# A change to a kernel

A Trainium2 kernel in raw Bass. Each change is traced through the code before it is run; then its result is given, and at the end why.

## The inputs

From the reference program:

~~~python
kernel_name = 'mk_gnn_ffn_d2_gnn_r16_b7a4e7'
~~~

The reference program's inputs, by name, type and shape:

~~~text
x: float32 [6250, 256]
src: int32 [100000]
dst: int32 [100000]
edge_attr_64: float32 [100000, 64]
L0_gnn_W_fc: float32 [256, 256]
L0_gnn_W_e: float32 [64, 256]
L0_gnn_attn_h: float32 [8, 32]
L0_gnn_attn_e: float32 [8, 32]
L0_gnn_attn_t: float32 [8, 32]
L0_gnn_bias: float32 [8, 32]
L0_ffn_sW1: float32 [256, 256]
L0_ffn_sb1: float32 [256]
L0_ffn_sW2: float32 [256, 128]
L0_ffn_sb2: float32 [128]
L0_ffn_sW3: float32 [128, 256]
L0_ffn_sb3: float32 [256]
L0_ffn_eW1: float32 [4, 256, 128]
L0_ffn_eb1: float32 [4, 128]
L0_ffn_eW2: float32 [4, 128, 64]
L0_ffn_eb2: float32 [4, 64]
L0_ffn_eW3: float32 [4, 64, 256]
L0_ffn_eb3: float32 [4, 256]
L0_ffn_gW: float32 [256, 4]
L0_ffn_gb: float32 [4]
L1_gnn_W_src: float32 [256, 256]
L1_gnn_gamma: float32 [256]
L1_gnn_beta: float32 [256]
L1_ffn_router_w: float32 [32, 256]
L1_ffn_router_b: float32 [32]
L1_ffn_W1: float32 [32, 256, 64]
L1_ffn_b1: float32 [32, 64]
L1_ffn_W2: float32 [32, 64, 256]
L1_ffn_b2: float32 [32, 256]
~~~

## The kernel

This version passes the check below. Parts that the changes do not touch are left out, as marked.

~~~python
from contextlib import ExitStack, contextmanager
import concourse.bass as bass
from concourse import mybir
fp32 = mybir.dt.float32
bf16 = mybir.dt.bfloat16
i32 = mybir.dt.int32
u32 = mybir.dt.uint32
ALU = mybir.AluOpType
ACT = mybir.ActivationFunctionType
AX = mybir.AxisListType
P = 125
N, E, D = 6250, 100000, 256
NT = N // P
EP = 128
ES = 784
# ... lines 16 to 18 left out
KD = D // 128
# ... lines 20 to 24 left out
NR = N + 2 + EP
QB = 112
UT = 16
TL = (N + NE * 127) // 128
# ... lines 29 to 31 left out
LOW = -1.0e30
# ... lines 33 to 35 left out
ds = bass.ds
PARTS = (slice(0, 112), slice(112, P))
def hold(eng, sem, value, pace):
    eng.wait_ge(sem, value)
    eng.sem_inc(pace, 1)
def rotate(eng, n, slots, first, rest):
    first(0, 0, 0)
    loops = (n - 2) // slots
    with eng.Fori(0, loops) as i:
# ... lines 45 to 48 left out
def alternate(eng, n, first, rest):
    first(0, 0)
    with eng.Fori(0, (n - 1) // 2) as i:
# ... lines 52 to 54 left out
def program(nc, x, src, dst, edge_attr, W_fc, W_e, attn_h, attn_e, attn_t, bias, sW1, sb1, sW2, sb2, sW3, sb3,
# ... lines 56 to 59 left out
    FT = dram("ft_rows", (N, D + H0))
    ETD = dram("et_rows", (N, H0))
# ... lines 62 to 65 left out
    RSUMD = dram("sums_by_rank", (N, D))
    XND = dram("normed_rows", (N, D))
    SORTD = dram("rows_by_expert", (TL * 128, PW))
    with ctx:
        def sb(stack, name, shape, dt=fp32):
            return stack.enter_context(nc.sbuf_tensor(name, shape, dt))
# ... lines 72 to 77 left out
        def gather_sem(name):
            return ctx.enter_context(nc.semaphore(name))
# ... lines 80 to 92 left out
        sem.gather = lambda name, n=1: [gather_sem(f"{name}{k}") for k in range(n)]
        pace = {e: ctx.enter_context(nc.semaphore(f"pace_{e}")) for e in ("pe", "act", "dve", "pool", "sp")}
# ... lines 95 to 98 left out
        iota = sb(ctx, "iota", [128, 128])
# ... lines 100 to 107 left out
        RELT = sb(ctx, "RELT", [EP, ES])
        BASEI = sb(ctx, "BASEI", [1, ES], i32)
        def xt(i):
            return X[:, ds(i * D, D)]
        with phase(), ExitStack() as s:
            X = sb(s, "X0", [P, NT * D])
            constants(nc, sem, ident, iota, below, ones, epsc)
            embed_nodes(nc, sb, ps, sem, sems, pace, x, W_fc, attn_h, attn_t, X, ST, MEAN, RSTD, ident, epsc, FT, ETD)
        with phase():
            prepare_edges(nc, sb, ps, sem, sems, pace, src, dst, edge_attr, W_e, attn_e, ident, iota, below,
                          ETD, STARTD, PRED, CONTD, RANKD, DEG, RDEG, FIRSTI, RANKI, SRCT, RELT, BASEI)
        with phase(), ExitStack() as s:
            ACC = sb(s, "ACC0", [128, KD * NR])
            attend(nc, sb, ps, sem, sems, pace, FT, PRED, CONTD, ident, iota, SRCT, RELT, BASEI, ACC)
            rank_rows(nc, sb, ps, sem, sems, pace, "a", ident, None, ACC, RSUMD)
        X = sb(ctx, "X", [P, NT * D])
        with phase():
            add_attention(nc, sb, sem, sems, pace, x, RSUMD, RANKI, bias, X, ST)
# ... lines 126 to 128 left out
        with phase(), ExitStack() as s:
# ... lines 130 to 133 left out
            ACC = sb(s, "ACC1", [128, KD * NR])
            sum_segments(nc, sb, ps, sem, sems, pace, "b", XND, iota, SRCT, RELT, BASEI, ACC)
# ... lines 136 to 145 left out
        with phase():
            norm_stats(nc, sb, sem, "d", X, ST, MEAN, RSTD, epsc)
            route_tokens(nc, sb, ps, sem, sems, router_w, router_b, X, MEAN, RSTD, ident, iota, below, ones, PAY, POSI, TE1, TE2)
            expert_tiles(nc, sb, ps, sem, sems, SORTD, PAY, POSI, TE1, TE2, M1, b1, M2, ident, out)
def constants(nc, sem, ident, iota, below, ones, epsc):
    set0 = sem("const_set")
    with nc.Block() as block:
        @block.gpsimd
        def _(pool):
# ... lines 155 to 158 left out
            nc.gpsimd.iota(iota[:, :], pattern=[[1, 128]], base=0, channel_multiplier=0,
# ... lines 160 to 165 left out
def norm_stats(nc, sb, sem, tag, X, ST, MEAN, RSTD, epsc, rows=False):
    stats_done, sd_done = sem(f"stats_done_{tag}"), sem(f"sd_done_{tag}")
    with ExitStack() as s:
        MV = sb(s, f"MV{tag}", [P, NT, 2])
        SD = sb(s, f"SD{tag}", [P, NT])
        with nc.Block() as block:
            @block.vector
            def _(dve):
                if rows:
                    with dve.Fori(0, NT // 10) as g:
# ... lines 176 to 185 left out
            def _(act):
                act.wait_ge(stats_done, 1)
                nc.scalar.activation(SD[:, :], MV[:, :, 1], ACT.Sqrt, bias=epsc[0:P, :]).then_inc(sd_done, 1)
def row_stats(nc, ST, X, i):
    nc.vector.bn_stats(ST[:, ds(i * 6, 6)], X[:, ds(i * D, D)])
def embed_nodes(nc, sb, ps, sem, sems, pace, x, W_fc, attn_h, attn_t, X, ST, MEAN, RSTD, ident, epsc, FT, ETD):
    x_in, w_in = sem("x_in"), sem("w_in")
    with ExitStack() as s:
# ... lines 194 to 230 left out
        with nc.Block() as block:
# ... lines 232 to 241 left out
            def _(pe):
                pe.sem_inc(xn_free, 2)
# ... lines 244 to 249 left out
                def rest(g, k, more):
# ... lines 251 to 253 left out
                    pe.sem_inc(xn_free, 1)
# ... lines 255 to 263 left out
            def _(act):
                act.sem_inc(row_ready, 2)
                def copy(g, k):
                    hold(act, t_ready, g + 1, pace["act"])
                    nc.scalar.activation(xnT[k][:, :], pT[k][:, 0:GT * KD * P], ACT.Copy).then_inc(xT_ready, 1)
                def rest(g, k, more):
# ... lines 270 to 273 left out
                    nc.scalar.activation(row[k][:, 0, :], pF[k][0][0:P, 0:WX], ACT.Copy)
                    nc.scalar.activation(row[k][:, 1, :], pF[k][1][0:P, 0:WX], ACT.Copy).then_inc(row_ready, 1)
                alternate(act, NGR, copy, rest)
            @block.sync
            def _(sp):
                for k in range(2):
                    sp.sem_inc(stored[k], 32)
# ... lines 281 to 287 left out
def prepare_edges(nc, sb, ps, sem, sems, pace, src, dst, edge_attr, W_e, attn_e, ident, iota, below,
                  ETD, STARTD, PRED, CONTD, RANKD, DEG, RDEG, FIRSTI, RANKI, SRCT, RELT, BASEI):
    C = 16
    NCH = ES // C
    with ExitStack() as s:
# ... lines 293 to 297 left out
        with ExitStack() as t:
# ... lines 299 to 316 left out
            with nc.Block() as block:
# ... lines 318 to 341 left out
                def _(dve):
                    nc.vector.memset(DXI[:, 0:1], -1)
                    nc.vector.memset(DXI[:, 1:ES + 1 - EP], N)
                    nc.vector.memset(DXI[:, ES + 1 - EP:ES + 1], N + 1)
# ... lines 346 to 381 left out
            hot, hot_free = sems("hot", 2), sems("hot_free", 2)
            ev = edge_attr[0:EF * ES, :].rearrange("(p j) d -> p (j d)", j=ES)
            el = edge_attr[EF * ES:E, :].rearrange("(o j) d -> o (j d)", o=1)
            with nc.Block() as block:
                @block.sync
                def _(sp):
                    for c in range(NCH):
# ... lines 389 to 394 left out
                        else:
                            sp.sem_inc(e_in[k], 16)
                @block.tensor
                def _(pe):
                    for k in range(2):
                        pe.sem_inc(e_free[k], 1)
                        pe.sem_inc(hot_free[k], 1)
                        pe.sem_inc(sc_free[k], 1)
                    nc.tensor.matmul(pH[0:P, 0:NT], ZB[:, 0:P], ZB[:, 0:NT], start=True, stop=False,
                                     skip_group_check=True)
                    def chunk(g, k):
# ... lines 406 to 411 left out
                        hold(pe, hot[k], g + 1, pace["pe"])
# ... lines 413 to 417 left out
                        pe.sem_inc(e_free[k], 1)
# ... lines 419 to 423 left out
                    with pe.Fori(0, NCH // 2) as g:
# ... lines 425 to 430 left out
                def _(act):
                    def chunk(g, k):
                        hold(act, tr[k], g + 1, pace["act"])
                        nc.scalar.activation(eT[k][:, 0:4 * EP], pE[k][:, 0:4 * EP], ACT.Copy)
                        nc.scalar.activation(eT[k][:, 4 * EP:8 * EP], pX[k][:, 0:4 * EP], ACT.Copy).then_inc(cp[k], 1)
                        hold(act, sc[k], g + 1, pace["act"])
                        nc.scalar.activation(V[:, ds((g * 2 + k) * (C * H0), C * H0)], pS[k][:, 0:C * H0],
                                             ACT.Copy).then_inc(sc_free[k], 1)
                    with act.Fori(0, NCH // 2) as g:
# ... lines 440 to 443 left out
                def _(dve):
                    def chunk(g, k):
                        j = (g * 2 + k) * C
                        hold(dve, hot_free[k], g + 1, pace["dve"])
                        for to, a, w in ((hotA, DA, P), (hotB, DB, NT)):
                            last = nc.vector.tensor_tensor(
                                to[k][:, :, :], iota[:, 0:w].unsqueeze(1).to_broadcast([EP, C, w]),
                                a[:, ds(j, C)].unsqueeze(2).to_broadcast([EP, C, w]), ALU.is_equal)
                        last.then_inc(hot[k], 1)
                    with dve.Fori(0, NCH // 2) as g:
# ... lines 454 to 489 left out
        with ExitStack() as t:
# ... lines 491 to 495 left out
            OFF = sb(t, "OFF", [EP, 1])
# ... lines 497 to 501 left out
            et_in, st = sem.gather("et_loaded")[0], sem.gather("starts")[0]
            in_, c0_in, v_done, out_ = sem("starts_in"), sem.gather("c0_in")[0], sem("parts_done"), sem("parts_out")
# ... lines 504 to 508 left out
            with nc.Block() as block:
                @block.gpsimd
                def _(pool):
                    pool.dma_start(ETS[:, :], ETD.rearrange("(p i) h -> p (i h)", i=NT)).then_inc(et_in, 16)
                    pool.wait_ge(et_in, 16)
                    for i in range(NT):
                        pool.indirect_dma_start(STARTD[:, :], bass.IndirectOffsetOnAxis(ap=FIRSTI[:, i:i + 1], axis=0),
                                                ETS[:, i * H0:(i + 1) * H0], None,
                                                bounds_check=EA - 1, oob_is_err=False).then_inc(st, 16)
                    pool.indirect_dma_start(C0[:, :], None, ETD[:, :],
# ... lines 519 to 544 left out
                def _(dve):
# ... lines 546 to 554 left out
                    nc.vector.tensor_scalar(OFF[:, :], pR[0][:, 0:1], 1.0, None, ALU.subtract)
                    dve.drain()
                    nc.vector.tensor_scalar(RK[:, :], RK[:, :], OFF[:, :], None, ALU.add).then_inc(rk_done, 1)
                    dve.wait_ge(rq_in, 32)
                    nc.vector.tensor_copy(BASEI[:, :], BASEF[:, :])
# ... lines 560 to 564 left out
                    for b in range(ES // QB):
                        dve.wait_ge(rt, b + 1)
                        nc.vector.tensor_copy(RELT[:, b * QB:(b + 1) * QB], pR[b % 2][:, 0:QB]).then_inc(rtc, 1)
# ... lines 568 to 573 left out
def attend(nc, sb, ps, sem, sems, pace, FT, PRED, CONTD, ident, iota, SRCT, RELT, BASEI, ACC):
    NCH = ES // UT
    SL = 3
    HT = UT // 2
    RW = D + H0
    with ExitStack() as s:
        G = [sb(s, f"G{k}", [EP, UT, RW]) for k in range(SL)]
        HOT = [sb(s, f"AHOT{k}", [EP, UT, EP]) for k in range(SL)]
# ... lines 582 to 584 left out
        SC = sb(s, "SCT", [EP, H0, UT])
# ... lines 586 to 599 left out
        R = {n: sb(s, f"R_{n}", [H0, UT]) for n in ("pc", "mn", "d0", "d1", "ta", "tw", "tn", "sb", "sn", "be", "aw", "an")}
# ... lines 601 to 612 left out
        NBK = 4
        pA = [ps(s, f"apA{m}", [128, 512]) for m in range(NBK)]
        MQ, SQ, FQ, GQ, CQ, PQ, WQ = range(7)
        ld, sel, sel2 = sem("parts_in"), sem("sel_set"), sem("sel_T")
        with nc.Block() as block:
# ... lines 618 to 624 left out
            def _(pool):
# ... lines 626 to 641 left out
                nc.gpsimd.iota(BU[:, :], pattern=[[-1, UT]], base=0, channel_multiplier=1,
                               allow_small_or_imprecise_dtypes=True).then_inc(sel2, 1)
            @block.vector
            def _(dve):
# ... lines 646 to 660 left out
                nc.vector.tensor_copy(pL[0:EP, 256:256 + EP], iota[0:EP, 0:EP])
# ... lines 662 to 666 left out
        g_in, pre_in = sem.gather("arows", SL), sems("pre_in", SL)
# ... lines 668 to 673 left out
        hot, hot_free, w_ready = sem("ahot"), sem("ahot_free"), sem("aweighted")
        fc_ready, val_ready = sems("firsts_ready", 2), sems("firsts_done", 2)
        prod, pfree = sems("aprod", NBK), sems("abank_free", NBK)
# ... lines 677 to 681 left out
        with nc.Block() as block:
            @block.gpsimd
            def _(pool):
                for t in range(ES):
# ... lines 686 to 688 left out
                    pool.indirect_dma_start(G[c % SL][:, m, :], None, FT[:, :],
                                            bass.IndirectOffsetOnAxis(ap=SRCT[:, t:t + 1], axis=0)
                                            ).then_inc(g_in[c % SL], 16)
            @block.sync
            def _(sp):
                pv = PRED.rearrange("(t p) h -> p t h", p=EP)
                def load(c, k, i, more=True):
                    hold(sp, pre_free, c + 1, pace["sp"])
                    sp.dma_start(PRE[k][:, :, :], pv[:, ds(c * UT, UT), :]).then_inc(pre_in[k], 16)
                sp.sem_inc(pre_free, SL)
                rotate(sp, NCH, SL, lambda c, k, i: None, load)
            @block.scalar
            def _(act):
                regs = [[act.alloc_register(f"abase{h}_{m}") for m in range(HT)] for h in range(2)]
                acc = ACC[:, :].rearrange("p (c r) -> p c r", c=KD)
                def penalties(c):
                    nc.scalar.activation(CT[:, :], CONTU[:, ds(c * EP, EP + 1)], ACT.Copy)
                    nc.scalar.activation(PEN[:, :], CONTU[:, ds(c * EP, EP + 1)], ACT.Identity, bias=LOWC[:, :],
                                         scale=-LOW).then_inc(pen_ready, 1)
# ... lines 708 to 713 left out
                def first(c, k, i):
                    act.sem_inc(fc_ready[1], 1)
# ... lines 716 to 718 left out
                def finish(h, n):
                    hold(act, val_ready[h], n, pace["act"])
                    for j in range(HT):
                        r = act.snap(regs[h][j], min_val=0, max_val=N + 1)
                        nc.scalar.activation(acc[:, :, ds(r, 1)], VAL[h][:, :, j:j + 1], ACT.Copy)
                def rest(c, k, i, more):
                    steps = {3: exponentials, 9: chain}
                    for h in range(2):
                        act.load(regs[h], BASEI[0:1, ds(c * UT + h * HT, HT)])
                        for j in range(HT):
# ... lines 729 to 732 left out
                            hold(act, prod[b], c * CPB + m // NBK + 1, pace["act"])
                            r = act.snap(regs[h][j], min_val=0, max_val=N + 1)
                            sums = pA[b][:, 0:2 * EP].rearrange("p (c r) -> p c r", c=KD)
                            act.drain()
                            nc.scalar.activation(LC[h][:, :, j:j + 1], acc[:, :, ds(r, 1)], ACT.Copy)
                            nc.scalar.activation(FC[h][:, :, j:j + 1], sums[:, :, 0:1], ACT.Copy)
                            nc.scalar.activation(acc[:, :, ds(r + 1, EP - 1)], sums[:, :, 1:EP], ACT.Copy).then_inc(pfree[b], 1)
                        hold(act, pfree[NBK - 1], c * CPB + (h + 1) * (CPB // 2) + 1, pace["act"])
                        act.sem_inc(fc_ready[h], 1)
# ... lines 742 to 746 left out
                act.load(regs[1], BASEI[0:1, 0:HT])
# ... lines 748 to 750 left out
            def _(pe):
                pe.sem_inc(g_free, SL * WG)
                pe.sem_inc(hot_free, SL)
                for b in range(NBK):
                    pe.sem_inc(pfree[b], 1)
# ... lines 756 to 763 left out
                def own_shares(c):
                    hold(pe, s_ready, c + 1, pace["pe"])
                    nc.tensor.matmul(pQ[:, 128:128 + UT], HSELT[:, :], R["be"][:, :], start=True, stop=True).then_inc(bu_ready, 1)
                def shares_before(c):
                    for n, v in enumerate((R["aw"], R["an"])):
# ... lines 769 to 778 left out
                def rest(c, k, i, more):
                    steps = {0: scores, 8: ends}
                    hold(pe, hot, c * 2 + 2, pace["pe"])
                    for m in range(UT):
# ... lines 783 to 787 left out
                        hold(pe, pfree[b], c * CPB + m // NBK + 1, pace["pe"])
                        for f in range(KD):
                            last = nc.tensor.matmul(pA[b][:, f * EP:(f + 1) * EP], G[k][:, m, f * 128:(f + 1) * 128],
                                                    HOT[k][:, m, :], start=True, stop=True)
                        last.then_inc(prod[b], 1)
                        if m % WB == WB - 1:
                            hold(pe, prod[b], c * CPB + m // NBK + 1, pace["pe"])
                            pe.sem_inc(g_free, 1)
                    pe.sem_inc(hot_free, 1)
# ... lines 797 to 802 left out
            def _(dve):
                def scores(c, k, i):
                    hold(dve, g_in[k], i * (16 * UT) + 16 * UT, pace["dve"])
                    hold(dve, pre_in[k], i * 16 + 16, pace["dve"])
                    nc.vector.tensor_tensor(SC[:, :, :].rearrange("p h m -> p m h"), G[k][:, :, D:RW], PRE[k][:, :, :], ALU.add)
                    dve.drain()
                    dve.sem_inc(pre_free, 1)
                    nc.vector.scalar_tensor_tensor(SC[:, :, :], SC[:, :, :], SLOPE, SC[:, :, :], ALU.mult,
                                                   ALU.max).then_inc(e_ready, 1)
                def onehots(c, k, h):
                    if h == 0:
                        dve.wait_ge(hot_free, c + 1)
                    nc.vector.tensor_tensor(HOT[k][:, h * HT:(h + 1) * HT, :],
                                            pL[0:EP, 256:256 + EP].unsqueeze(1).to_broadcast([EP, HT, EP]),
                                            RELT[:, ds(c * UT + h * HT, HT)].unsqueeze(2).to_broadcast([EP, HT, EP]),
                                            ALU.is_equal).then_inc(hot, 1)
# ... lines 819 to 846 left out
                def joint_maxima(c):
# ... lines 848 to 854 left out
                    nc.vector.tensor_tensor(R["pc"][:, :], ends_of(CQ), MR[:, 0:UT], ALU.add)
                    dve.drain()
                    nc.vector.tensor_tensor(R["mn"][:, :], ends_of(FQ), R["pc"][:, :], ALU.max)
                    nc.vector.tensor_copy(MR[:, 0:1], MR[:, UT:UT + 1])
                    dve.drain()
                    nc.vector.tensor_tensor(XA[:, 0, :], R["pc"][:, :], R["mn"][:, :], ALU.subtract)
                    nc.vector.tensor_tensor(XA[:, 1, :], ends_of(FQ), R["mn"][:, :], ALU.subtract)
# ... lines 862 to 864 left out
                def joint_shares(c):
                    dve.wait_ge(xe_ready, c + 1)
                    nc.vector.tensor_tensor(R["d0"][:, :], XA[:, 0, :], WP[:, 1:UT + 1], ALU.mult)
                    nc.vector.tensor_tensor(R["d1"][:, :], ends_of(SQ), XA[:, 2, :], ALU.mult)
                    nc.vector.tensor_tensor(R["sb"][:, :], ends_of(GQ), XA[:, 1, :], ALU.mult)
                    dve.drain()
                    nc.vector.tensor_tensor_scan(TR[:, 1:UT + 1], R["d0"][:, :], R["d1"][:, :], TR[:, 0:1], ALU.mult, ALU.add)
                    dve.drain()
                    nc.vector.tensor_tensor(R["ta"][:, :], TR[:, 0:UT], XA[:, 0, :], ALU.mult)
                    dve.drain()
                    nc.vector.tensor_tensor(R["sn"][:, :], R["ta"][:, :], R["sb"][:, :], ALU.add)
                    nc.vector.tensor_tensor(R["tw"][:, :], R["ta"][:, :], WP[:, 0:UT], ALU.mult)
                    nc.vector.tensor_copy(TR[:, 0:1], TR[:, UT:UT + 1])
                    dve.drain()
                    nc.vector.reciprocal(R["sn"][:, :], R["sn"][:, :])
                    nc.vector.tensor_tensor(R["tn"][:, :], R["ta"][:, :], R["tw"][:, :], ALU.subtract)
                    nc.vector.tensor_copy(WP[:, 0:1], WP[:, UT:UT + 1])
                    dve.drain()
                    nc.vector.tensor_tensor(R["be"][:, :], R["sb"][:, :], R["sn"][:, :], ALU.mult)
                    nc.vector.tensor_tensor(R["aw"][:, :], R["tw"][:, :], R["sn"][:, :], ALU.mult)
                    nc.vector.tensor_tensor(R["an"][:, :], R["tn"][:, :], R["sn"][:, :], ALU.mult).then_inc(s_ready, 1)
                    nc.vector.tensor_tensor(U["rest"][:, :], U["a"][:, :], U["own"][:, :], ALU.subtract)
                def attention(c):
                    dve.wait_ge(bu_ready, c + 1)
                    nc.vector.tensor_tensor(BU[:, :], pQ[:, 128:128 + UT], MSEL[:, :], ALU.mult)
                    dve.drain()
                    nc.vector.tensor_reduce(BU1[:, :], BU[:, :], AX.X, ALU.add)
                    dve.drain()
                    nc.vector.scalar_tensor_tensor(U["a"][:, :], U["own"][:, :], BU1[:, 0:1], U["rest"][:, :],
                                                   ALU.mult, ALU.add).then_inc(a_ready, 1)
                def weight(c, k, n):
                    if n == 0:
                        dve.wait_ge(at_ready, c + 1)
                    m = n * WB
                    v = G[k][:, m:m + WB, 0:D].rearrange("p m (h d) -> p m h d", d=HD)
                    nc.vector.tensor_tensor(v, v, pV[0:EP, 0:128].rearrange("p (h m) -> p h m", m=UT)[:, :, m:m + WB].rearrange("p h m -> p m h").unsqueeze(3)
                                            .to_broadcast([EP, WB, H0, HD]), ALU.mult).then_inc(w_ready, 1)
                def shares_before(c, k):
                    hold(dve, su_ready, c + 1, pace["dve"])
                    nc.vector.tensor_copy(AL[k][:, :, :, :],
                                          pL[:, 0:2 * KD * UT].rearrange("p (n f m) -> p n f m", f=KD, m=UT))
                def firsts(n, k, h):
                    a = slice(h * HT, (h + 1) * HT)
                    dve.wait_ge(fc_ready[h], n)
                    nc.vector.tensor_tensor(FT1[h][:, :, :], LC[h][:, :, :], AL[k][:, 1, :, a], ALU.mult)
                    dve.drain()
                    nc.vector.tensor_tensor(FT1[h][:, :, :], FT1[h][:, :, :], FC[h][:, :, :], ALU.add)
                    dve.drain()
                    for f in range(KD):
                        last = nc.vector.tensor_tensor_scan(VAL[h][:, f, :], AL[k][:, 0, f, a], FT1[h][:, f, :],
                                                            VAL[1 - h][:, f, HT - 1:HT], ALU.mult, ALU.add)
                    last.then_inc(val_ready[h], 1)
                def first(c, k, i):
                    scores(c, k, i)
                    maxima(c)
                    onehots(c, k, 0)
                    sums(c)
                    joint_maxima(c)
                    onehots(c, k, 1)
                    joint_shares(c)
                    attention(c)
                def rest(c, k, i, more):
                    n, (kn, rn) = c + 1, slots_of(k, i)
                    if more:
                        scores(n, kn, rn)
                    weight(c, k, 0)
                    if more:
                        maxima(n)
                    weight(c, k, 1)
                    if more:
                        onehots(n, kn, 0)
                    shares_before(c, k)
                    firsts(c + 1, (k - 1) % SL, 1)
                    if more:
                        sums(n)
                    weight(c, k, 2)
                    if more:
                        joint_maxima(n)
                    weight(c, k, 3)
                    firsts(c + 1, k, 0)
                    if more:
                        joint_shares(n)
                        onehots(n, kn, 1)
                        attention(n)
                rotate(dve, NCH, SL, first, rest)
# ... lines 950 to 1018 stand in the diff
        col = [sb(s, f"col{tag}{k}", [128, KD * P]) for k in range(K)]
        row = [sb(s, f"rrow{tag}{k}", [P, D]) for k in range(K)]
        pT = [ps(s, f"pRT{tag}{k}", [128, 512]) for k in range(K)]
        W = sb(s, f"RWT{tag}", [128, KD, D])
        w_in = sem(f"rank_w_in_{tag}")
        c_ready, t_ready, r_ready, r_out = (sems(f"col_ready_{tag}", K), sems(f"rank_T_{tag}", K),
                                            sems(f"rrow_ready_{tag}", K), sems(f"rrow_out_{tag}", K))
        with nc.Block() as block:
            @block.scalar
            def _(act):
                v = ACC[:, :].rearrange("p (c r) -> p c r", c=KD)
                for k in range(K):
                    act.sem_inc(t_ready[k], 1)
                with act.Fori(0, NT // K) as g:
                    for k in range(K):
                        hold(act, t_ready[k], g + 1, pace["act"])
                        nc.scalar.activation(col[k][:, :].rearrange("p (c r) -> p c r", c=KD),
                                             v[:, :, ds((g * K + k) * P, P)], ACT.Copy).then_inc(c_ready[k], 1)
            @block.tensor
            def _(pe):
                if weight is not None:
                    pe.wait_ge(w_in, 16)
                with pe.Fori(0, NT // K) as g:
                    for k in range(K):
                        hold(pe, c_ready[k], g + 1, pace["pe"])
                        hold(pe, r_ready[k], g + 1, pace["pe"])
                        for c in range(KD):
                            if weight is None:
                                last = nc.tensor.transpose(pT[k][0:P, c * 128:(c + 1) * 128], col[k][:, c * P:(c + 1) * P],
                                                           ident[:, :])
                            else:
                                last = nc.tensor.matmul(pT[k][0:P, 0:D], col[k][:, c * P:(c + 1) * P], W[:, c, :],
                                                        start=(c == 0), stop=(c == KD - 1))
                        last.then_inc(t_ready[k], 1)
            @block.vector
            def _(dve):
                for k in range(K):
                    dve.sem_inc(r_ready[k], 1)
                with dve.Fori(0, NT // K) as g:
                    for k in range(K):
                        hold(dve, t_ready[k], g + 2, pace["dve"])
                        hold(dve, r_out[k], g * 16 + 16, pace["dve"])
                        nc.vector.tensor_copy(row[k][:, :], pT[k][0:P, 0:D]).then_inc(r_ready[k], 1)
            @block.sync
            def _(sp):
                if weight is not None:
                    sp.dma_start(W[:, :, :], weight.rearrange("(k p) n -> p k n", p=128)).then_inc(w_in, 16)
                for k in range(K):
                    sp.sem_inc(r_out[k], 16)
                with sp.Fori(0, NT // K) as g:
                    for k in range(K):
                        hold(sp, r_ready[k], g + 2, pace["sp"])
                        sp.dma_start(RSUMD[ds((g * K + k) * P, P), :], row[k][:, :]).then_inc(r_out[k], 16)
                for k in range(K):
                    sp.wait_ge(r_out[k], 16 * (NT // K + 1))
def add_attention(nc, sb, sem, sems, pace, x, RSUMD, RANKI, bias, X, ST):
    K = 5
    b_in = sem("bias_in")
    with ExitStack() as s:
        Y = [sb(s, f"Y{k}", [P, K * D]) for k in range(2)]
        idx = [sb(s, f"yidx{k}", [P, K], i32) for k in range(2)]
        BI = sb(s, "BI", [P, D])
        y_in, y_free, idx_ready = sem.gather("y_in", 2), sems("y_free", 2), sems("yidx_ready", 2)
        with nc.Block() as block:
            @block.sync
            def _(sp):
                xv = x.rearrange("(p i) d -> p (i d)", i=NT)
                sp.dma_start(X[0:112, :], xv[0:112, :], max_dma_last_dim=4096).then_inc(b_in, 16)
                sp.dma_start(X[112:P, :], xv[112:P, :], max_dma_last_dim=4096).then_inc(b_in, 16)
                sp.dma_start(BI[:, :], bias.rearrange("h d -> (h d)").partition_broadcast(P)).then_inc(b_in, 16)
                sp.wait_ge(b_in, 48)
            @block.gpsimd
            def _(pool):
                with pool.Fori(0, NT // (2 * K)) as g:
                    for k in range(2):
                        hold(pool, y_free[k], g + 1, pace["pool"])
                        nc.gpsimd.memset(Y[k][:, :], 0.0).then_inc(idx_ready[k], 1)
                        nc.gpsimd.tensor_copy(idx[k][:, :], RANKI[:, ds((g * 2 + k) * K, K)]).then_inc(idx_ready[k], 1)
                        hold(pool, idx_ready[k], g * 2 + 2, pace["pool"])
                        for m in range(K):
                            pool.indirect_dma_start(Y[k][:, m * D:(m + 1) * D], None, RSUMD[:, :],
                                                    bass.IndirectOffsetOnAxis(ap=idx[k][:, m:m + 1], axis=0),
                                                    bounds_check=N - 1, oob_is_err=False).then_inc(y_in[k], 16)
            @block.vector
            def _(dve):
                for k in range(2):
                    dve.sem_inc(y_free[k], 1)
                dve.wait_ge(b_in, 48)
                with dve.Fori(0, NT // (2 * K)) as g:
                    for k in range(2):
# ... lines 1109 to 1116 left out
                        dve.sem_inc(y_free[k], 1)
                        for m in range(K):
                            row_stats(nc, ST, X, (g * 2 + k) * K + m)
def store_normed(nc, sb, sem, sems, pace, X, MEAN, RSTD, XND):
    K = 5
    with ExitStack() as s:
# ... lines 1123 to 1125 left out
        with nc.Block() as block:
            @block.vector
            def _(dve):
                with dve.Fori(0, NT // (2 * K)) as g:
# ... lines 1130 to 1136 left out
            def _(sp):
                for k in range(2):
                    sp.sem_inc(n_out[k], 32)
                with sp.Fori(0, NT // (2 * K)) as g:
# ... lines 1141 to 1146 left out
def gated_experts(nc, sb, ps, sem, sems, pace, sW1, sb1, sW2, sb2, sW3, sb3, eW1, eb1, eW2, eb2, eW3, eb3, gW, gb,
                  X, ST, MEAN, RSTD, ident, ones):
    NB = NG * EH2 // 128
    with ExitStack() as s:
# ... lines 1151 to 1187 left out
        NM = KD + 1 + NG + NB
        bank = [n % 3 for n in range(NM)]
        per = [bank.count(b) for b in range(3)]
# ... lines 1191 to 1227 left out
        with nc.Block() as block:
# ... lines 1229 to 1307 left out
            def _(act):
                def normed(g, k):
                    hold(act, t_ready, g + 1, pace["act"])
                    nc.scalar.activation(xT[k][:, :, :].rearrange("p c (k q) -> p k c q", q=P),
                                         pT[:, 0:GT * KD * P].rearrange("p (k c q) -> p k c q", c=KD, q=P),
                                         ACT.Copy).then_inc(x_ready, 1)
# ... lines 1314 to 1322 left out
                def rest(g, k, more):
                    def mid(n, to, b):
                        hold(act, m_ready[bank[n]], g * per[bank[n]] + n // 3 + 1, pace["act"])
                        nc.scalar.activation(to, pM[bank[n]][:, 0:GC], ACT.Relu, bias=b).then_inc(m_read[bank[n]], 1)
# ... lines 1327 to 1337 left out
                    hold(act, m_read[bank[NM - 1]], (g + 1) * per[bank[NM - 1]] + 1, pace["act"])
                    act.sem_inc(e2_ready, 1)
# ... lines 1340 to 1343 left out
            def _(pe):
                for b in range(3):
                    pe.sem_inc(m_read[b], 1)
                for m in range(GT):
                    pe.sem_inc(o_read[m], 1)
                pe.sem_inc(l_read, 1)
                pe.sem_inc(wt_copied, 1)
# ... lines 1351 to 1374 left out
                def rest(g, k, more):
                    def mid(n, pairs):
                        hold(pe, m_read[bank[n]], g * per[bank[n]] + n // 3 + 1, pace["pe"])
                        for c, (w, v) in enumerate(pairs):
                            last = nc.tensor.matmul(pM[bank[n]][:, 0:GC], w, v, start=(c == 0), stop=(c == len(pairs) - 1))
                        last.then_inc(m_ready[bank[n]], 1)
# ... lines 1381 to 1387 left out
                    for b in range(3):
                        n = max(n for n in range(KD + NG) if bank[n] == b)
# ... lines 1390 to 1399 left out
                    hold(pe, m_read[bank[KD + NG]], g * per[bank[KD + NG]] + (KD + NG) // 3 + 2, pace["pe"])
# ... lines 1401 to 1413 left out
def mean_layer(nc, sb, ps, sem, sems, pace, RSUMD, RANKI, RDEG, gamma, beta, W1, W2, b2, M1, M2, X, ST, MEAN,
               RSTD, ident, epsc):
    K = 5
    with ExitStack() as s:
        GA = sb(s, "GA", [128, KD])
        BE = sb(s, "BE", [128, KD])
        Z = sb(s, "Z", [128, KD, N])
        BST = sb(s, "BST", [128, KD, NT, 6])
        BMV = sb(s, "BMV", [128, KD, 2])
        SC = sb(s, "SC", [128, KD])
        SH = sb(s, "SH", [128, KD])
# ... lines 1425 to 1430 left out
        w_in, y_in, y_free, idx_ready = sem("bn_w_in"), sem.gather("my_in", 2), sems("my_free", 2), sems("midx_ready", 2)
        x_ready, z_ready, t_ready, b_read = (sems("mxn_ready", K), sems("mz_ready", K), sems("mz_T", K),
                                             sems("mz_copied", K))
        with nc.Block() as block:
# ... lines 1435 to 1449 left out
            def _(pool):
                with pool.Fori(0, NT // (2 * K)) as g:
                    for k in range(2):
# ... lines 1453 to 1456 left out
                        for m in range(K):
                            pool.indirect_dma_start(Y[k][:, m * D:(m + 1) * D], None, RSUMD[:, :],
                                                    bass.IndirectOffsetOnAxis(ap=idx[k][:, m:m + 1], axis=0),
                                                    bounds_check=N - 1, oob_is_err=False).then_inc(y_in[k], 16)
            @block.vector
            def _(dve):
                for k in range(2):
                    dve.sem_inc(y_free[k], 1)
                with dve.Fori(0, NT // (2 * K)) as g:
                    for k in range(2):
# ... lines 1467 to 1476 left out
                        dve.sem_inc(y_free[k], 1)
# ... lines 1478 to 1483 left out
            def _(act):
                with act.Fori(0, NT // K) as g:
                    for m in range(K):
                        hold(act, t_ready[m], g + 1, pace["act"])
                        nc.scalar.activation(Z[:, :, ds((g * K + m) * P, P)],
                                             pT[m][:, 0:2 * P].rearrange("p (c q) -> p c q", c=KD), ACT.Copy).then_inc(b_read[m], 1)
            @block.tensor
            def _(pe):
                for m in range(K):
                    pe.sem_inc(b_read[m], 1)
                with pe.Fori(0, NT // K) as g:
# ... lines 1495 to 1502 left out
        with nc.Block() as block:
# ... lines 1504 to 1518 left out
            def _(act):
                act.wait_ge(agg, 1)
                nc.scalar.activation(SC[:, :], SH[:, :], ACT.Sqrt, bias=epsc[:, :]).then_inc(sq, 1)
        zr_ready, zt_ready, zx_done = sems("zr_ready", K), sems("zT_psum", K), sems("z_added", K)
        with nc.Block() as block:
            @block.scalar
            def _(act):
                for m in range(K):
                    act.sem_inc(zt_ready[m], 1)
                with act.Fori(0, NT // K) as g:
                    for m in range(K):
                        hold(act, zt_ready[m], g + 1, pace["act"])
                        for c in range(KD):
                            last = nc.scalar.activation(zr[m][:, c, :], Z[:, c, ds((g * K + m) * P, P)], ACT.Relu,
                                                        bias=SH[:, c:c + 1], scale=SC[:, c:c + 1])
                        last.then_inc(zr_ready[m], 1)
            @block.tensor
            def _(pe):
                for m in range(K):
                    pe.sem_inc(zx_done[m], 1)
                with pe.Fori(0, NT // K) as g:
# ... lines 1540 to 1546 left out
            def _(dve):
                with dve.Fori(0, NT // K) as g:
# ... lines 1549 to 1568 left out
def route_tokens(nc, sb, ps, sem, sems, router_w, router_b, X, MEAN, RSTD, ident, iota, below, ones, PAY, POSI, TE1, TE2):
    NGR = NT // GT
    with ExitStack() as s:
        RWN = sb(s, "RWN", [NE, D])
        RW = sb(s, "RW", [128, KD, NE])
# ... lines 1574 to 1599 left out
        with nc.Block() as block:
# ... lines 1601 to 1606 left out
            def _(pool):
                nc.gpsimd.memset(ONEM[:, :], 1.0).then_inc(id_set, 1)
                nc.gpsimd.memset(FIRST[:, :], 1.0).then_inc(id_set, 1)
                nc.gpsimd.iota(IDF[:, :], pattern=[[1, NT]], base=0, channel_multiplier=NT,
                               allow_small_or_imprecise_dtypes=True).then_inc(id_set, 1)
                nc.gpsimd.iota(IDEC[:, :], pattern=[[-1, NE]], base=NE, channel_multiplier=0,
# ... lines 1613 to 1616 left out
            def _(act):
                act.wait_ge(id_set, 5)
                nc.scalar.activation(PAY[:, :, D], MEAN[:, :], ACT.Copy)
                nc.scalar.activation(PAY[:, :, D + 1], RSTD[:, :], ACT.Copy)
                nc.scalar.activation(PAY[:, :, PW - 1], IDF[:, :], ACT.Copy).then_inc(pay_ready, 1)
                for g in range(NGR):
# ... lines 1623 to 1626 left out
                    nc.scalar.activation(xT[k][:, :, :].rearrange("p c (k q) -> p k c q", q=P),
                                         pT[k][:, 0:GT * KD * P].rearrange("p (k c q) -> p k c q", c=KD, q=P),
                                         ACT.Copy).then_inc(x_ready, 1)
                    nc.scalar.activation(PAY[:, g * GT:(g + 1) * GT, 0:D],
                                         X[:, g * GT * D:(g + 1) * GT * D].rearrange("p (m d) -> p m d", d=D),
                                         ACT.Copy).then_inc(pay_ready, 1)
# ... lines 1633 to 1668 left out
            def _(dve):
# ... lines 1670 to 1731 left out
                for q in range(2):
                    nc.vector.tensor_tensor(ge, iota[0:1, q * HL:(q + 1) * HL].unsqueeze(2).to_broadcast([1, HL, NE]),
# ... lines 1734 to 1743 left out
def expert_tiles(nc, sb, ps, sem, sems, SORTD, PAY, POSI, TE1, TE2, M1, b1, M2, ident, out):
    S = 4
    TS = 16
    RG = 16
    with ExitStack() as s:
# ... lines 1749 to 1761 left out
        put = sem.gather("tokens_sorted")[0]
        out_done = sem.gather("rows_out", S)
# ... lines 1764 to 1767 left out
        with nc.Block() as block:
# ... lines 1769 to 1778 left out
            def _(pool):
                for i in range(NT):
                    pool.indirect_dma_start(SORTD[:, :], bass.IndirectOffsetOnAxis(ap=POSI[:, i:i + 1], axis=0),
                                            PAY[:, i, :], None).then_inc(put, 16)
                for j in range(TL):
                    pool.wait_ge(o_ready, j + 1)
                    pool.indirect_dma_start(out[:, :], bass.IndirectOffsetOnAxis(ap=ID[j % S][:, :], axis=0),
                                            O[j % S][:, :], None, bounds_check=N - 1, oob_is_err=False).then_inc(out_done[j % S], 16)
# ... lines 1787 to 1789 left out
            def _(pe):
# ... lines 1791 to 1800 left out
                def first_layer(j):
                    if j % RG == 0:
                        pe.load(regs1, TE1[0:1, j:j + RG])
                    r = pe.snap(regs1[j % RG], min_val=0, max_val=(NE - 1) * EH)
# ... lines 1805 to 1816 left out
                def second_layer(j):
                    if j % RG == 0:
                        pe.load(regs2, TE2[0:1, j:j + RG])
                    r = pe.snap(regs2[j % RG], min_val=0, max_val=(NE - 1) * D)
# ... lines 1821 to 1837 left out
            def _(act):
                for j in range(TL + 2):
                    if j < TL:
# ... lines 1841 to 1843 left out
                        nc.scalar.activation(xT[j % 2][:, :], pT[j % 2][:, 0:KD * 128], ACT.Copy).then_inc(x_ready, 1)
                    n = j - 2
                    if 0 <= n < TL:
# ... lines 1847 to 1851 left out
                        nc.scalar.activation(hT[n % 2][0:EH, :], pR[n % 2][0:EH, 0:128], ACT.Relu).then_inc(r_ready, 1)
            @block.vector
            def _(dve):
                for k in range(2):
                    nc.vector.memset(hT[k][EH:EH + 1, :], 1.0).then_inc(one_set, 1)
                regs = [dve.alloc_register(f"tb1_{m}") for m in range(RG)]
# ... lines 1858 to 1865 left out
                def hidden(j):
                    if j % RG == 0:
                        dve.load(regs, TE1[0:1, j:j + RG])
                    r = dve.snap(regs[j % RG], min_val=0, max_val=(NE - 1) * EH)
# ... lines 1870 to 1893 left out
def kernel(**inputs):
# ... lines 1895 to 1904 left out
    args.append(nc.dram_tensor("out_0_dram", (N, D), _mybir.dt.from_np(_np.dtype("float32")), kind="ExternalOutput").ap())
# ... lines 1906 to 1908 left out
~~~

## The check

Each version is built for the chip and then run in the instruction-level simulator with its race detector on. The run must end, and the outputs must be finite and agree with the reference within bounds. A version can fail by a data race, a semaphore race, a deadlock, NaN or inf, wrong values, a read of memory that it has not written, or a refusal by the build. The simulator fills memory that was never written with NaN and refuses most reads of bytes that still belong to an earlier tile.

## Change 1, to the kernel above

~~~diff
--- before.py
+++ after.py
@@ -950,69 +950,79 @@
                 firsts(NCH + 1, (NCH - 1) % SL, 1)
 def sum_segments(nc, sb, ps, sem, sems, pace, tag, TABLE, iota, SRCT, RELT, BASEI, ACC):
     K = 8
+    R = 4
+    NG8 = ES // K
     with ExitStack() as s:
-        G = [[sb(s, f"G{tag}{k}_{m}", [EP, D]) for m in range(K)] for k in range(2)]
+        G = [[sb(s, f"G{tag}{k}_{m}", [EP, D]) for m in range(K)] for k in range(R)]
         HOT = [sb(s, f"HOT{tag}{k}", [EP, K, EP]) for k in range(2)]
         OFF = [sb(s, f"OFF{tag}{k}", [EP, K, EP]) for k in range(2)]
         NREL = [sb(s, f"NREL{tag}{k}", [EP, K]) for k in range(2)]
         pA = [ps(s, f"pA{tag}{m}", [128, 512]) for m in range(K)]
-        g_in = [sem.gather(f"rows_in_{tag}{k}", K) for k in range(2)]
+        g_in = [sem.gather(f"rows_in_{tag}{k}", K) for k in range(R)]
         hot, prod = sems(f"onehot_{tag}", 2), sems(f"prod_{tag}", K)
         pfree = sems(f"sum_bank_free_{tag}", K)
+        def groups(eng, body):
+            with eng.Fori(0, NG8 // R) as g:
+                for k in range(R):
+                    body(g, g * R + k, k)
+            for k in range(NG8 % R):
+                body(NG8 // R, NG8 // R * R + k, k)
         with nc.Block() as block:
             @block.gpsimd
             def _(pool):
                 for t in range(ES):
                     g, m = divmod(t, K)
-                    if m == 0 and g >= 2:
-                        pool.wait_ge(prod[K - 1], g + 1)
-                    pool.indirect_dma_start(G[g % 2][m][:, :], None, TABLE[:, :],
+                    if m == 0 and g >= R:
+                        pool.wait_ge(prod[K - 1], g - R + 3)
+                    pool.indirect_dma_start(G[g % R][m][:, :], None, TABLE[:, :],
                                             bass.IndirectOffsetOnAxis(ap=SRCT[:, t:t + 1], axis=0)
-                                            ).then_inc(g_in[g % 2][m], 16)
+                                            ).then_inc(g_in[g % R][m], 16)
             @block.tensor
             def _(pe):
                 pe.sem_inc(prod[K - 1], 2)
-                with pe.Fori(0, ES // (2 * K)) as g:
-                    for k in range(2):
-                        hold(pe, hot[k], g + 1, pace["pe"])
-                        for m in range(K):
-                            hold(pe, g_in[k][m], g * 16 + 16, pace["pe"])
-                            pe.wait_ge(pfree[m], g * 2 + k + 1)
-                            for c in range(KD):
-                                last = nc.tensor.matmul(pA[m][:, c * EP:(c + 1) * EP], G[k][m][:, c * 128:(c + 1) * 128],
-                                                        HOT[k][:, m, :], start=True, stop=True)
-                            last.then_inc(prod[m], 1)
+                def group(r, g, k):
+                    hold(pe, hot[k % 2], r * 2 + k // 2 + 1, pace["pe"])
+                    for m in range(K):
+                        hold(pe, g_in[k][m], r * 16 + 16, pace["pe"])
+                        pe.wait_ge(pfree[m], g + 1)
+                        for c in range(KD):
+                            o = (k % 2) * KD * EP + c * EP
+                            last = nc.tensor.matmul(pA[m][:, o:o + EP], G[k][m][:, c * 128:(c + 1) * 128],
+                                                    HOT[k % 2][:, m, :], start=True, stop=True)
+                        last.then_inc(prod[m], 1)
+                groups(pe, group)
             @block.scalar
             def _(act):
-                with act.Fori(0, ES // (2 * K)) as g:
-                    for k in range(2):
-                        nc.scalar.activation(NREL[k][:, :], RELT[:, ds((g * 2 + k) * K, K)], ACT.Copy, scale=-1.0)
-                        act.drain()
-                        for m in range(K):
-                            nc.scalar.activation(OFF[k][:, m, :], iota[0:EP, 0:EP], ACT.Abs, bias=NREL[k][:, m:m + 1])
-                        act.drain()
-                        act.wait_ge(prod[K - 1], g * 2 + k + 1)
-                        nc.scalar.activation(HOT[k][:, :, :], OFF[k][:, :, :], ACT.Relu, bias=1.0,
-                                             scale=-1.0).then_inc(hot[k], 1)
+                def group(r, g, k):
+                    k2 = k % 2
+                    nc.scalar.activation(NREL[k2][:, :], RELT[:, ds(g * K, K)], ACT.Copy, scale=-1.0)
+                    act.drain()
+                    for m in range(K):
+                        nc.scalar.activation(OFF[k2][:, m, :], iota[0:EP, 0:EP], ACT.Abs, bias=NREL[k2][:, m:m + 1])
+                    act.drain()
+                    act.wait_ge(prod[K - 1], g + 1)
+                    nc.scalar.activation(HOT[k2][:, :, :], OFF[k2][:, :, :], ACT.Relu, bias=1.0,
+                                         scale=-1.0).then_inc(hot[k2], 1)
+                groups(act, group)
             @block.vector
             def _(dve):
                 for m in range(K):
-                    dve.sem_inc(pfree[m], 1)
+                    dve.sem_inc(pfree[m], 2)
                 nc.vector.memset(ACC[:, :], 0.0)
                 dve.drain()
                 regs = [dve.alloc_register(f"base_{tag}{m}") for m in range(K)]
                 acc = ACC[:, :].rearrange("p (c r) -> p c r", c=KD)
-                with dve.Fori(0, ES // (2 * K)) as g:
-                    for k in range(2):
-                        t = (g * 2 + k) * K
-                        dve.load(regs, BASEI[0:1, ds(t, K)])
-                        for m in range(K):
-                            r = dve.snap(regs[m], min_val=0, max_val=N + 1)
-                            dve.wait_ge(prod[m], g * 2 + k + (3 if m == K - 1 else 1))
-                            nc.vector.tensor_tensor(acc[:, :, ds(r, EP)], acc[:, :, ds(r, EP)],
-                                                    pA[m][:, 0:2 * EP].rearrange("p (c r) -> p c r", c=KD),
-                                                    ALU.add).then_inc(pfree[m], 1)
-                            dve.drain()
+                def group(r, g, k):
+                    dve.load(regs, BASEI[0:1, ds(g * K, K)])
+                    for m in range(K):
+                        b = dve.snap(regs[m], min_val=0, max_val=N + 1)
+                        dve.wait_ge(prod[m], g + (3 if m == K - 1 else 1))
+                        o = (k % 2) * KD * EP
+                        nc.vector.tensor_tensor(acc[:, :, ds(b, EP)], acc[:, :, ds(b, EP)],
+                                                pA[m][:, o:o + KD * EP].rearrange("p (c r) -> p c r", c=KD),
+                                                ALU.add).then_inc(pfree[m], 1)
+                        dve.drain()
+                groups(dve, group)
 def rank_rows(nc, sb, ps, sem, sems, pace, tag, ident, weight, ACC, RSUMD):
     K = 5
     with ExitStack() as s:
~~~

### Trace

1. The diff is one hunk, all in `sum_segments`.
- `R = 4`, `NG8 = 784 // 8 = 98`. `G` and `g_in` grow from 2 sets of 8 to 4 sets of 8.
- New helper `groups`: `Fori(0, 24)` over 4 groups, then a tail of `98 % 4 = 2` groups with r = 24, g = 96, 97, k = 0, 1.
- Pool: slot `g % R`, wait `prod[K - 1] >= g - R + 3`.
- PE: waits on `hot[k % 2]`, `g_in[k][m]`, `pfree[m]`. The output moves to columns `(k % 2) * 256 + c * 128` of `pA[m]`.
- ACT: same body under `k2 = k % 2`.
- DVE: the first increment of `pfree[m]` goes from 1 to 2, and the read moves to columns `o:o + 256` of `pA[m]`.

2. Coverage of groups. The loop gives g = 4r + k for r = 0..23, so g = 0..95, and the tail gives 96 and 97. Since 4r is even, `k % 2` equals `g % 2` throughout. The largest slice, `ds(97 * 8, 8)`, ends at 784 = ES, inside `RELT` and `BASEI`.

3. Does the pool overwrite a `G` slot that PE still reads? `prod[7]` starts at 2 from `pe.sem_inc(prod[K - 1], 2)` and stands at j + 3 once group j's last matmul completes. The pool waits for `g - R + 3 = g - 1`.
- g = 4 needs 3, so group 0, the previous user of slot 0, is done.
- g = 50 needs 49, so group 46 is done, and 46 % 4 = 50 % 4 = 2.
- g = 97 needs 96, so group 93 is done, in slot 1.

The increment rides on the last matmul of m = 7. The Trainium skill page "TensorE: Matmul & The Clock Gate" states that matmuls complete in program order, so the reads of m = 0..6 are covered as well. The slot is free when the gather is issued.

4. `g_in[k][m]` counts. Slot k gets one DMA per trip r, adding 16 each, and PE waits for `r * 16 + 16`: 16 at r = 0, 384 at r = 23, 400 in the tail for k = 0, 1. Can two DMAs on one semaphore be in flight together? The gather for group g + 4 waits for group g's matmuls, which waited for the earlier full count. Only one DMA per semaphore is outstanding.

5. `hot[k % 2]` counts. `hot[p]` gains 1 for each group of parity p, so group g needs g // 2 + 1. The code asks `r * 2 + k // 2 + 1`: g = 0 gives 1, g = 1 gives 1, g = 2 gives 2, g = 3 gives 2, g = 4 gives 3, g = 97 (r = 24, k = 1) gives 49 = 97 // 2 + 1. The values agree. ACT rewrites `HOT[k2]` after `act.wait_ge(prod[K - 1], g + 1)`, which means group g - 2 has finished reading it. For g = 0, 1 the initial 2 meets the wait. ACT's next increment of `hot[p]`, for group g + 2, needs `prod[7] >= g + 3`, which comes after PE has passed its wait for g, so each wait has one increment that meets it.

6. DVE waits on `prod[m]`. For m < 7, `prod[m]` is g + 1 after group g, and for m = 7 it is g + 3, matching `g + (3 if m == K - 1 else 1)`. The columns read, `o = (k % 2) * 256` to o + 256, are the ones PE wrote for that group with `start=True`: 0..255 for even g, 256..511 for odd g. The widest end is 512 fp32, which fills the `[128, 512]` tile exactly. Every column read has been written first.

7. `pfree[m]` and the bank. Each `pA[m]` is 512 fp32 = 2 KiB per partition, one PSUM bank, and eight tiles take all eight banks. `pfree[m]` now starts at 2 and is 2 + (number of DVE reads of `pA[m]` completed). PE waits `pe.wait_ge(pfree[m], g + 1)`.
- g = 0 needs 1, met at the start.
- g = 1 needs 2, also met at the start, with no DVE read done.
- g = 2 needs 3, so DVE's read of group 0 is done.
- g = 97 needs 98, so DVE's read of group 95 is done.

Reuse of the same columns is therefore ordered: group g writes the half last read for g - 2. Before the change the start value 1 made g = 1 wait for the read of group 0, so PE and DVE took turns on the bank.

8. Can PE now write `pA[m]` while DVE reads it? For g = 1, m = 0, PE's waits are `hot[1] >= 1`, `g_in[1][0] >= 16` and `pfree[0] >= 2`. ACT raises `hot[1]` after `prod[7] >= 2`, which depends on PE only. The gather for g = 1 has no wait. None of the three involves DVE's `tensor_tensor`. So the matmuls into `pA[0][:, 256:512]` are unordered against DVE's read of `pA[0][:, 0:256]` for group 0, released by `prod[0] >= 1`. In the other direction, DVE's read waits only on group 0's matmul. Both accesses span 128 partitions, so they meet in all four quadrants of the same bank.

9. Do disjoint columns make this legal? The Trainium skill page "PSUM — Partial Sum Buffer" states that two engines on one bank and quadrant at once raise `PSUM_COLLISION` even at different addresses, that colliding reads return wrong data, and that guarding must go by bank and quadrant, not by address. The only line that kept the two engines apart was the initial `dve.sem_inc(pfree[m], 1)`, and it now reads 2. The same unordered pair recurs for every m and every g ≥ 1: a write of group g against a read of group g - 1. This is a PSUM bank conflict that nothing orders.

10. Written-bits. A `start=True` matmul clears the bits of the whole bank but leaves the data, and every matmul here starts its own group and overwrites. The other half's values stay readable, so no sum is corrupted by this route.

11. Deadlock. PE at g needs DVE at g - 2, ACT at g and the pool at g. ACT needs PE at g - 2, the pool needs PE at g - 4, and DVE needs PE at g. Every cross-group wait points backwards, so no cycle forms.

12. Space and semaphores. `G` grows by 16 tiles of 1 KiB to 32 KiB. `ACC` is 2 × 6380 × 4 = 51040 bytes, `X` is 50 × 256 × 4 = 51200 bytes, `HOT` and `OFF` take 16 KiB. The other live tensors are left out, so no total can be formed. Gather semaphores rise by 16, and the kernel's full count depends on lines that are left out, 80 to 92 among them.

13. Weighing. The counts on `prod`, `hot` and `g_in` close, and no hang appears. A refusal for semaphores or space would come first but is not shown by the printed lines. The fault of steps 8 and 9 is a missing order that exists on every schedule, first between PE's write for group 1 into `pA[0]` and DVE's read for group 0. The run is expected to stop there with a data race in the form of a PSUM bank conflict.

Verdict before the run: it fails with a data race (chance of passing: 20 in 100).

### Result

The version failed with a data race.

~~~text
PsumBankConflict: PSUM bank conflict (core 0): DVE READ(pAb0) and the earlier PE WRITE(pAb0) both use PSUM bank 0, partitions 0-31, and nothing orders them: the earlier instruction is PE instruction #4815 and engine DVE is only synchronized with PE instructions through #4799.
Prior Instruction I-13423 :  PE Matmult out=[dt.float32@pAb0_set+384:[[512, 128], [1, 128]]] in=[dt.float32@HOTb1_set:[[1024, 128], [1, 128]], dt.float32@Gb1_0_set+128:[[256, 128], [1, 128]]] start_tensor_calc=True stop_tensor_calc=True tile_size=(128, 128) tile_position=(0, 0)  update:S[prod_b0]++1
Current Instruction I-13787 : DVE TensorTensor out=[dt.float32@ACC1_set:R[DVE_tmp_13790][[12760, 128], [6380, 2], [1, 128]]] in=[dt.float32@ACC1_set:R[DVE_tmp_13790][[12760, 128], [6380, 2], [1, 128]], dt.float32@pAb0_set:[[512, 128], [1, 256]]] op=AluOpType.add  update:S[sum_bank_free_b0]++1
~~~

## Trying a fix

Steps 8 and 9 found it. `pAb0_set+384` with `Gb1_0_set+128` is group 1's `c = 1` matmul, #4815; #4799 stands 16 earlier, one group's matmuls. The repair must make PE wait for the previous read; all eight banks are taken, so `pfree[m]` must start at 1.

~~~diff
--- before.py
+++ after.py
@@ -1008,5 +1008,5 @@
             def _(dve):
                 for m in range(K):
-                    dve.sem_inc(pfree[m], 2)
+                    dve.sem_inc(pfree[m], 1)
                 nc.vector.memset(ACC[:, :], 0.0)
                 dve.drain()
~~~

Group g's matmuls into `pA[m]` now need g completed reads, so the read of group g - 1 precedes them, while the read of g still waits for `prod[m]`. Every wait still points backwards. The four gather slots stay; the alternating halves stay but are harmless. The build already accepted the added tiles and semaphores. The remaining risk is a fault in the deeper ring or the tail that the early stop hid; steps 2 to 6 argue against it. Chance of passing: 94 in 100.

The patched version passed the check.

The run confirms that with `pfree[m]` starting at 1 the conflict is gone and that four gather slots and the tail pass; the patched version was not run on a chip. The patch cures the fault, but gives up overlap of PE's group g with DVE's read of g - 1 on `pA[m]`, so the alternating halves gain nothing. "must start at 1" is too strong: packing two values of m per bank, four banks per parity, would also separate the groups, provided that the two values in a bank share one guard: DVE reads neither before both are written, and PE writes neither before both are read.

## Why change 1 failed

The rule comes from the message and agrees with the Trainium skill page "PSUM — Partial Sum Buffer": two engines may not touch one bank and quadrant at once, even at disjoint columns. The same PE wait stood in the original kernel, where the start value 1 made group g wait for the read of g - 1.

By that page a chip is harmed whenever the two overlap: `PSUM_COLLISION`, status 1004, and wrong read data (not run on hardware).

The trace in hindsight. Steps 7 to 9 decided it. Step 12 left the space total and the semaphore count open because the lines were left out; the version built and ran with `R = 4`, which settles both doubts. The failing run tested step 11's finding of no deadlock only as far as group 1. The patched version ran to its end with a stricter PE wait, on group g - 1 instead of g - 2, which agrees with that step.

To carry over. When a change double-buffers matmul outputs by column halves of one 2 KiB PSUM tile or otherwise loosens the wait that frees a bank, check whether PE's write to one part of the bank is ordered against another engine's access to any other part: the guard must hold per bank and quadrant, whatever the columns.
